# A change to a kernel

A Trainium2 kernel in Tile for eight cores. Each change is traced through the code before it is run; then its result is given, and at the end why.

## The inputs

From the reference program:

~~~python
kernel_name = 'mk_audio_tower_d1_tok_aud1d512_r4_cd9c0c'
~~~

The reference program's inputs, by name, type and shape, before any split over the cores:

~~~text
x: bfloat16 [4, 20000]
L0_tok_W: bfloat16 [48, 128]
L0_tok_b: bfloat16 [128]
L0_tok_effective_scale: bfloat16 [1]
L0_attn_q_real: bfloat16 [128]
L0_attn_q_imag: bfloat16 [128]
L0_attn_k_real: bfloat16 [128]
L0_attn_k_imag: bfloat16 [128]
L0_attn_v_real: bfloat16 [128]
L0_attn_v_imag: bfloat16 [128]
L0_ffn_W_router: bfloat16 [128, 8]
L0_ffn_W1: bfloat16 [8, 128, 512]
L0_ffn_b1: bfloat16 [8, 512]
L0_ffn_W2: bfloat16 [8, 512, 128]
L0_ffn_b2: bfloat16 [8, 128]
~~~

## The kernel

This version passes the check below. Lines that stand in the diff are not repeated here, as marked.

~~~python
import numpy as np
import ml_dtypes
import concourse.bass as bass
from concourse import mybir
F32 = mybir.dt.float32
BF16 = mybir.dt.bfloat16
ALU = mybir.AluOpType
ACT = mybir.ActivationFunctionType
AX = mybir.AxisListType
P = 104
HALF = 416
NK = 832
D = 128
E = 8
EPS = 1e-5
def input_shard_spec():
    return {"x": (("core_a", "core_b"), None)}
def _consts():
    n = np.arange(128)
# ... lines 20 to 41 stand in the diff
    a = list(ap.ap)
    return bass.AP(ap.tensor, ap.offset, [a[0], [0, n], *a[1:]])
# ... lines 44 to 347 stand in the diff
~~~

## The check

Each version is built for the chip and then run in the instruction-level simulator with its race detector on. The run must end, and the outputs must be finite and agree with the reference within bounds. A version can fail by a data race, a semaphore race, a deadlock, NaN or inf, wrong values, a read of memory that it has not written, or a refusal by the build. The simulator fills memory that was never written with NaN and refuses most reads of bytes that still belong to an earlier tile. Tile gives a tile its slot at its first write; tiles of one tag take their slots in the order in which the code first writes them, while other ready work may be reordered; a deadlock over slots is found when the kernel is built.

## Change 1, to the kernel above

~~~diff
--- before.py
+++ after.py
@@ -20,22 +20,8 @@
     th = 2 * np.pi * (np.outer(n, n) % 128) / 128
     c = np.cos(th) / np.sqrt(128)
     s = np.sin(th) / np.sqrt(128)
-    tie = np.tile(np.arange(8) * 1e-6, (128, 1))
-    return np.concatenate([np.eye(128), c, s, tie], axis=1).astype(ml_dtypes.bfloat16)
+    return np.concatenate([np.eye(128), c, s], axis=1).astype(ml_dtypes.bfloat16)
 I32 = mybir.dt.int32
-def rsqrt(v, out, x, tmp):
-    y, e, h = tmp
-    v.tensor_scalar(y.bitcast(I32), x.bitcast(I32), -0.5, 1597463007.0, ALU.mult, ALU.add)
-    if x.shape[-1] == 1:
-        v.scalar_tensor_tensor(e, y, x, y, ALU.mult, ALU.mult)
-    else:
-        v.tensor_tensor(e, y, y, ALU.mult)
-        v.tensor_tensor(e, e, x, ALU.mult)
-    v.tensor_scalar(e, e, -1.0, 1.0, ALU.mult, ALU.add)
-    v.tensor_scalar(h, e, 0.3125, 0.375, ALU.mult, ALU.add)
-    v.tensor_tensor(h, h, e, ALU.mult)
-    v.scalar_tensor_tensor(h, h, 0.5, e, ALU.add, ALU.mult)
-    v.scalar_tensor_tensor(out, h, 1.0, y, ALU.add, ALU.mult)
 def bc(ap, n):
     return bass.AP(ap.tensor, ap.offset, [*ap.ap, [0, n]])
 def bc_mid(ap, n):
@@ -44,304 +30,408 @@
 def kernel(tc, ins, outs):
     nc = tc.nc
     v, sc, te, gp = nc.vector, nc.scalar, nc.tensor, nc.gpsimd
-    x = ins["x"]
-    out = outs[0]
-    pid = nc.partition_id()
-    half = pid % 2
     with (
         tc.sbuf_pool(name="w", bufs=1) as w,
         tc.sbuf_pool(name="work", bufs=2) as wk,
         tc.sbuf_pool(name="hp", bufs=3) as hp,
-        tc.psum_pool(name="big", bufs=2) as pbig,
-        tc.psum_pool(name="sm", bufs=4) as psm,
+        tc.psum_pool(name="big", bufs=3) as pbig,
+        tc.psum_pool(name="sm", bufs=2) as psm,
+        tc.manual_schedule(),
     ):
-        xr = w.tile([P, 2, 120], BF16, name="xr")
-        x_ap = x[:, :]
+        body(tc, nc, v, sc, te, gp, ins, outs[0], w, wk, hp, pbig, psm)
+def body(tc, nc, v, sc, te, gp, ins, out, w, wk, hp, pbig, psm):
+    x = ins["x"]
+    fil_src = {nm: ins["L0_attn_" + nm][:].unsqueeze(1) for nm in
+               ["q_real", "k_real", "v_real", "q_imag", "k_imag", "v_imag"]}
+    xr = w.tile([P, 2, 120], BF16, name="xr")
+    x_ap = x[:, :]
+    nc.sync.dma_start(out=xr[:], in_=bass.AP(x_ap.tensor, x_ap.offset, [[96, P], [9984, 2], [1, 120]]))
+    cst = w.tile([128, 128 * 3], BF16, name="cst")
+    cdr = nc.inline_tensor(_consts(), name="consts_k")
+    sc.dma_start(out=cst[:], in_=cdr[:, :])
+    ident, cm, sm = cst[:, 0:128], cst[:, 128:256], cst[:, 256:384]
+    wa = w.tile([49, D], BF16, name="wa")
+    nc.sync.dma_start(out=wa[0:48, :], in_=ins["L0_tok_W"][:, :])
+    sc.dma_start(out=wa[48:49, :], in_=ins["L0_tok_b"][:].unsqueeze(0))
+    es = w.tile([P, 1], BF16, name="es")
+    gp.dma_start(out=es[:], in_=bass.AP(ins["L0_tok_effective_scale"][:].tensor, 0, [[0, P], [1, 1]]))
+    filb = w.tile([128, 6], BF16, name="filb")
+    for i, nm in enumerate(["q_real", "k_real", "v_real", "q_imag", "k_imag", "v_imag"]):
+        eng = (nc.sync, nc.sync, gp, sc, sc, gp)[i]
+        eng.dma_start(out=filb[:, i : i + 1], in_=fil_src[nm])
+    wr = w.tile([128, E], BF16, name="wr")
+    gp.dma_start(out=wr[:], in_=ins["L0_ffn_W_router"][:, :])
+    wrl = w.tile([128, E], BF16, name="wrl")
+    wr_ap = ins["L0_ffn_W_router"][:, :]
+    gp.dma_start(out=wrl[:], in_=bass.AP(wr_ap.tensor, 127 * E, [[0, 128], [1, E]]))
+    b2 = w.tile([E, D], BF16, name="b2")
+    gp.dma_start(out=b2[:], in_=ins["L0_ffn_b2"][:, :])
+    w1 = w.tile([128, E, 512], BF16, name="w1")
+    w1l = w.tile([127, E, 512], BF16, name="w1l")
+    w2 = w.tile([128, E, 4, D], BF16, name="w2")
+    w1_ap = ins["L0_ffn_W1"][:, :, :]
+    nc.sync.dma_start(out=w1[127:128, :, :], in_=ins["L0_ffn_b1"][:, :].unsqueeze(0))
+    for g in range(4):
+        es_ = slice(2 * g, 2 * g + 2)
+        nc.sync.dma_start(out=w1[0:127, es_, :], in_=w1_ap[es_, 0:127].rearrange("e c h -> c e h"))
         nc.sync.dma_start(
-            out=xr[:],
-            in_=bass.AP(x_ap.tensor, x_ap.offset, [[96, P], [9984, 2], [1, 120]]),
+            out=w1l[:, es_, :],
+            in_=bass.AP(w1_ap.tensor, 2 * g * 65536 + 127 * 512, [[0, 127], [65536, 2], [1, 512]]),
         )
-        cst = w.tile([128, 128 * 3 + 8], BF16, name="cst")
-        cdr = nc.inline_tensor(_consts(), name="consts_k")
-        nc.scalar.dma_start(out=cst[:], in_=cdr[:, :])
-        ident, cm, sm = cst[:, 0:128], cst[:, 128:256], cst[:, 256:384]
-        tie = cst[:, 384:392]
-        wa = w.tile([49, D], BF16, name="wa")
-        nc.sync.dma_start(out=wa[0:48, :], in_=ins["L0_tok_W"][:, :])
-        nc.sync.dma_start(out=wa[48:49, :], in_=ins["L0_tok_b"][:].unsqueeze(0))
-        es = w.tile([P, 1], BF16, name="es")
-        nc.scalar.dma_start(out=es[:], in_=ins["L0_tok_effective_scale"][:].unsqueeze(0).partition_broadcast(P)
-                            if False else bass.AP(ins["L0_tok_effective_scale"][:].tensor, 0, [[0, P], [1, 1]]))
-        filb = w.tile([128, 6], BF16, name="filb")
-        for i, nm in enumerate(["q_real", "k_real", "v_real", "q_imag", "k_imag", "v_imag"]):
-            eng = nc.gpsimd if i % 2 else nc.scalar
-            eng.dma_start(out=filb[:, i : i + 1], in_=ins["L0_attn_" + nm][:].unsqueeze(1))
-        wr = w.tile([128, E], BF16, name="wr")
-        nc.gpsimd.dma_start(out=wr[:], in_=ins["L0_ffn_W_router"][:, :])
-        wrl = w.tile([128, E], BF16, name="wrl")
-        wr_ap = ins["L0_ffn_W_router"][:, :]
-        nc.gpsimd.dma_start(out=wrl[:], in_=bass.AP(wr_ap.tensor, 127 * E, [[0, 128], [1, E]]))
-        b2 = w.tile([E, D], BF16, name="b2")
-        nc.gpsimd.dma_start(out=b2[:], in_=ins["L0_ffn_b2"][:, :])
-        w1 = w.tile([128, E, 512], BF16, name="w1")
-        w1l = w.tile([128, E, 512], BF16, name="w1l")
-        w2 = w.tile([128, E, 4, D], BF16, name="w2")
-        w1_ap = ins["L0_ffn_W1"][:, :, :]
-        for g in range(4):
-            es_ = slice(2 * g, 2 * g + 2)
-            nc.sync.dma_start(out=w1[:, es_, :], in_=w1_ap[es_].rearrange("e c h -> c e h"))
-            nc.sync.dma_start(
-                out=w1l[:, es_, :],
-                in_=bass.AP(w1_ap.tensor, 2 * g * 65536 + 127 * 512, [[0, 128], [65536, 2], [1, 512]]),
+    for g in range(4):
+        es_ = slice(2 * g, 2 * g + 2)
+        nc.sync.dma_start(
+            out=w2[:, es_], in_=ins["L0_ffn_W2"][:, :, :][es_].rearrange("e (k p) c -> p e k c", p=128)
+        )
+    pidt = te.partition_id() % 2
+    pidv = v.partition_id() % 2
+    fz = w.tile([128, 512], BF16, name="fz")
+    v.memset(fz[:], 0.0)
+    segT = w.tile([49, NK], BF16, name="segT")
+    v.memset(segT[:], 1.0)
+    ones = w.tile([128, 128], BF16, name="ones")
+    v.memset(ones[:], 1.0)
+    segS = w.tile([128, 896], BF16, name="segS")
+    v.memset(segS[:], 0.0)
+    bmat = w.tile([128, 128], BF16, name="bmat")
+    v.memset(bmat[:], 0.0)
+    wv = w.tile([128, D], BF16, name="wv")
+    v.memset(wv[:], 0.0)
+    vv = w.tile([128, 7, 132], BF16, name="vv")
+    v.memset(vv[:, 0:6, 128:129], 1.0)
+    v.memset(vv[:, 6, :], 0.0)
+    v.memset(vv[0:64, 6, 128:129], 1.0)
+    def warm(n, cols=512):
+        for _ in range(n):
+            f = psm.tile([128, 512], F32, name="warm", tag="sm")
+            te.matmul(f[:, 0:cols], fz[:, 0:128], fz[:, 0:cols], start=True, stop=True)
+    warm(7)
+    tt = w.tile([P, 6], F32, name="tt")
+    sc.activation(tt[:, 0:1], es[:], ACT.Tanh)
+    ps = pbig.tile([48, NK], BF16, name="pseg", tag="big")
+    for i in range(8):
+        h, j = divmod(i, 4)
+        te.transpose(ps[:, i * P : (i + 1) * P], xr[:, h, 24 * j : 24 * j + 48], ident[0:P, 0:P])
+        if i == 3:
+            sc.copy(segT[0:48, 0:HALF], ps[:, 0:HALF])
+    v.tensor_copy(segT[0:48, HALF:NK], ps[:, HALF:NK])
+    wsum = w.tile([49, 2], F32, name="wsum")
+    wmu = w.tile([49, 2], BF16, name="wmu")
+    wc = w.tile([49, D], BF16, name="wc")
+    v.tensor_reduce(wsum[:, 0:1], wa[:], AX.X, ALU.add)
+    v.tensor_scalar(wsum[:, 1:2], wsum[:, 0:1], 1.0 / D, None, ALU.mult)
+    v.tensor_copy(wmu[:, 0:1], wsum[:, 1:2])
+    v.tensor_scalar(wc[:], wa[:], wsum[:, 1:2], None, ALU.subtract)
+    v.tensor_tensor(wmu[:, 1:2], wsum[:, 1:2], wmu[:, 0:1], ALU.subtract)
+    zp = pbig.tile([P, 2, 4, D], F32, name="zp", tag="big")
+    mp = psm.tile([P, 8], F32, name="mp", tag="sm")
+    st = w.tile([P, 14, 8], F32, name="st")
+    SS, U2, MEAN2, VAR, EU, Y, A, S_, H, UN, TH, MM, R, G = (st[:, i, :] for i in range(14))
+    junk = w.tile([P, 8, D], BF16, name="junk")
+    for i in range(8):
+        h, j = divmod(i, 4)
+        seg_i = segT[:, i * P : (i + 1) * P]
+        te.matmul(zp[:, h, j, :], seg_i, wa[:], start=True, stop=True)
+        if i in (0, 2, 4, 6, 7):
+            v.scalar_tensor_tensor(junk[:, i, :], zp[:, h, j, :], 1.0, zp[:, h, j, :], ALU.mult, ALU.mult,
+                                   accum_out=SS[:, i : i + 1])
+        else:
+            sc.activation(junk[:, i, :], zp[:, h, j, :], ACT.Square, accum_out=SS[:, i : i + 1])
+    for i in range(8):
+        seg_i = segT[:, i * P : (i + 1) * P]
+        te.matmul(mp[:, i : i + 1], seg_i, wmu[:, 0:1], start=True, stop=False)
+        te.matmul(mp[:, i : i + 1], seg_i, wmu[:, 1:2], start=False, stop=True)
+    v.tensor_tensor(tt[:, 1:2], tt[:, 0:1], tt[:, 0:1], ALU.mult)
+    v.tensor_scalar(tt[:, 3:4], tt[:, 0:1], 0.0, 2.0, ALU.is_ge, ALU.mult)
+    v.tensor_scalar(tt[:, 1:2], tt[:, 1:2], 1e-30, None, ALU.max)
+    v.tensor_scalar(tt[:, 3:4], tt[:, 3:4], 1.0, None, ALU.subtract)
+    v.tensor_scalar(U2, SS, tt[:, 1:2], 1e-30, ALU.mult, ALU.max)
+    v.reciprocal(tt[:, 2:3], tt[:, 1:2])
+    v.tensor_scalar(Y.bitcast(I32), U2.bitcast(I32), -0.5, 1597463007.0, ALU.mult, ALU.add)
+    v.tensor_scalar(tt[:, 2:3], tt[:, 2:3], EPS, None, ALU.mult)
+    v.tensor_tensor(A, Y, U2, ALU.mult)
+    v.tensor_tensor(tt[:, 4:5], tt[:, 0:1], tt[:, 3:4], ALU.mult)
+    v.tensor_tensor(S_, A, Y, ALU.mult)
+    v.tensor_tensor(MEAN2, mp[:], mp[:], ALU.mult)
+    v.tensor_scalar(H, S_, 0.375, -1.25, ALU.mult, ALU.add)
+    v.scalar_tensor_tensor(VAR, SS, 1.0 / D, MEAN2, ALU.mult, ALU.subtract)
+    v.tensor_tensor(H, H, S_, ALU.mult)
+    v.tensor_scalar(EU, U2, tt[:, 2:3], None, ALU.mult)
+    v.scalar_tensor_tensor(UN, H, 1.875, A, ALU.add, ALU.mult)
+    sc.activation(TH, UN, ACT.Tanh)
+    sc.preload_act_table_set("natural_log_exp_and_others")
+    RU = G
+    v.scalar_tensor_tensor(RU, H, 1.875, Y, ALU.add, ALU.mult)
+    Y2, A2, S2, H2, VM, YM = (w.tile([P, 8], F32, name=f"ch{i}")[:] for i in range(6))
+    v.scalar_tensor_tensor(VM, TH, 0.996, VAR, ALU.min, ALU.mult)
+    v.tensor_scalar(MM, TH, 0.996, tt[:, 3:4], ALU.min, ALU.mult)
+    v.scalar_tensor_tensor(VM, TH, 0.996, VM, ALU.min, ALU.mult)
+    v.scalar_tensor_tensor(G, RU, tt[:, 4:5], MM, ALU.mult, ALU.mult)
+    v.tensor_tensor(VM, VM, EU, ALU.add)
+    v.tensor_scalar(Y2.bitcast(I32), VM.bitcast(I32), -0.5, 1597463007.0, ALU.mult, ALU.add)
+    v.tensor_tensor(A2, Y2, VM, ALU.mult)
+    v.tensor_tensor(YM, Y2, MM, ALU.mult)
+    v.tensor_tensor(S2, A2, Y2, ALU.mult)
+    v.tensor_scalar(H2, S2, 0.375, -1.25, ALU.mult, ALU.add)
+    v.tensor_tensor(H2, H2, S2, ALU.mult)
+    v.scalar_tensor_tensor(R, H2, 1.875, YM, ALU.add, ALU.mult)
+    fil = w.tile([128, 6], F32, name="fil")
+    gp.tensor_copy(fil[:], filb[:])
+    ps = psm.tile([128, 49], BF16, name="pwt", tag="sm")
+    te.transpose(ps[:], wc[:], ident[0:49, 0:49])
+    wct = w.tile([128, 49], BF16, name="wct")
+    sc.copy(wct[:], ps[:])
+    warm(3)
+    ps = psm.tile([128, 2, 49], F32, name="pcsw", tag="sm")
+    te.matmul(ps[:, 0, :], cm, wct[:], start=True, stop=True)
+    te.matmul(ps[:, 1, :], sm, wct[:], start=True, stop=True)
+    t1 = w.tile([128, 2, 49], F32, name="t1")
+    t2 = w.tile([128, 2, 49], F32, name="t2")
+    sc.copy(t1[:], ps[:])
+    sc.copy(t2[:, 0, :], ps[:, 1, :])
+    sc.mul(t2[:, 1, :], ps[:, 0, :], -1.0)
+    y = w.tile([128, 2, 3, 49], BF16, name="yfil")
+    yt = w.tile([128, 3, 2, 49], F32, name="yt")
+    for i in range(3):
+        gp.tensor_scalar(yt[:, i], t1[:], fil[:, i : i + 1], None, ALU.mult)
+        gp.scalar_tensor_tensor(y[:, :, i, :], t2[:], fil[:, 3 + i : 4 + i], yt[:, i], ALU.mult, ALU.add)
+    warm(6)
+    ps = psm.tile([128, 2, 49], F32, name="ppq", tag="sm")
+    te.matmul(ps[:], cm, y[:, 0, 0:2, :], start=True, stop=False)
+    te.matmul(ps[:], sm, y[:, 1, 0:2, :], start=False, stop=True)
+    pqk = w.tile([128, 2, 49], BF16, name="pqk")
+    sc.copy(pqk[:], ps[:])
+    ps = psm.tile([49, D], F32, name="pwv", tag="sm")
+    te.matmul(ps[:], y[:, 0, 2, :], cm, start=True, stop=False)
+    te.matmul(ps[:], y[:, 1, 2, :], sm, start=False, stop=True)
+    sc.copy(wv[0:49, :], ps[:])
+    warm(2)
+    ps = psm.tile([49, 49], F32, name="pb", tag="sm")
+    te.matmul(ps[:], pqk[:, 0, :], pqk[:, 1, :], start=True, stop=True)
+    sc.mul(bmat[0:49, 0:49], ps[:], float(1.0 / np.sqrt(128.0)))
+    warm(4)
+    wrp = w.tile([128, E], BF16, name="wrp")
+    gp.tensor_tensor(wrp[:], wr[:], wrl[:], ALU.subtract)
+    for e in range(E):
+        gp.tensor_tensor(w1[0:127, e, :], w1[0:127, e, :], w1l[:, e, :], ALU.subtract)
+    ws = w.tile([P, 2, 4, 49], BF16, name="ws")
+    xb = xr[:]
+    r4 = R.rearrange("p (h j) -> p h j", h=2)
+    sc.copy(ws[:, :, :, 48], r4)
+    ps = pbig.tile([49, NK], BF16, name="pseg2", tag="big")
+    for h in range(2):
+        xwin = bass.AP(xb.tensor, xb.offset + 120 * h, [xb.ap[0], [24, 4], [1, 48]])
+        v.tensor_tensor(ws[:, h, :, 0:48], xwin, bc(r4[:, h, :], 48), ALU.mult)
+        for j in range(4):
+            i = 4 * h + j
+            te.transpose(ps[:, i * P : (i + 1) * P], ws[:, h, j, :], ident[0:P, 0:P])
+    sc.copy(segS[0:49, 0:HALF], ps[:, 0:HALF])
+    v.tensor_copy(segS[0:49, HALF:NK], ps[:, HALF:NK])
+    v.tensor_copy(segS[0:49, NK:896], ps[:, 0:64])
+    hres = w.tile([P, 4, D], F32, name="hres")
+    v.tensor_tensor(
+        hres[:],
+        zp[:, bass.ds(pidv, 1)].rearrange("p o j d -> p (o j) d"),
+        bc(G.rearrange("p (h j) -> p h j", h=2)[:, bass.ds(pidv, 1), :].rearrange("p o j -> p (o j)"), D),
+        ALU.mult,
+    )
+    qp = psm.tile([128, HALF], F32, name="qp", tag="sm")
+    te.matmul(qp[:], bmat[:], segS[:, bass.ds(pidt * HALF, HALF)], start=True, stop=True)
+    qt = w.tile([128, HALF], BF16, name="qt")
+    sc.copy(qt[:, 0:208], qp[:, 0:208])
+    sc.copy(qt[:, 208:HALF], qp[:, 208:HALF])
+    def v_part(g):
+        vp = psm.tile([128, 4, D], F32, name="vp", tag="sm")
+        for i in range(4 if g == 0 else 3):
+            c = 4 * g + i
+            te.matmul(vp[:, i, :], segS[:, c * 128 : (c + 1) * 128], wv[:], start=True, stop=True)
+        if g == 0:
+            sc.copy(vv[:, 0:4, 0:D], vp[:])
+        else:
+            sc.copy(vv[:, 4:6, 0:D], vp[:, 0:2, :])
+            sc.copy(vv[0:64, 6, 0:D], vp[0:64, 2, :])
+    x2T = w.tile([128, 4, P], BF16, name="x2T")
+    acc = w.tile([P, 4, D], F32, name="acc")
+    sT_, pT_, op_, mv_, rs_ = {}, {}, {}, {}, {}
+    s_, dg_ = {}, {}
+    def scores(j):
+        s = s_[j] = pbig.tile([P, 2, 512], F32, name="s", tag="big")
+        for h in range(2):
+            te.matmul(s[:, h, 0:HALF], qt[:, j * P : (j + 1) * P], segS[:, h * HALF : (h + 1) * HALF],
+                      start=True, stop=True)
+    def rowmax(j):
+        nm = wk.tile([P, 1], BF16, name="nm")
+        v.tensor_reduce(nm[:], s_[j][:, :, 0:HALF], AX.XY, ALU.max, negate=True)
+        dg = dg_[j] = wk.tile([P, P], BF16, name="dg")
+        v.tensor_tensor(dg[:], ident[0:P, 0:P], bc(nm[:, 0], P), ALU.mult)
+    def scores_t(j):
+        q_j = qt[:, j * P : (j + 1) * P]
+        sT = pbig.tile([128, 2, 4, 128], F32, name="sT", tag="big")
+        pT = pT_[j] = wk.tile([128, 7, P], BF16, name="pT")
+        for b in range(2):
+            nb = 4 if b == 0 else 3
+            te.matmul(sT[:, b, 0:nb, 0:P], ones[0:P, :], bc_mid(dg_[j][:], nb), start=True, stop=True)
+            for i in range(nb):
+                c = 4 * b + i
+                te.matmul(sT[:, b, i, 0:P], segS[:, c * 128 : (c + 1) * 128], q_j, start=False, stop=True,
+                          skip_group_check=True)
+            sc.activation(pT[:, 4 * b : 4 * b + nb, :], sT[:, b, 0:nb, 0:P], ACT.Exp)
+    def pv(j):
+        op = op_[j] = psm.tile([P, 129], F32, name="op", tag="sm")
+        for c in range(7):
+            te.matmul(op[:], pT_[j][:, c, :], vv[:, c, 0:129], start=c == 0, stop=c == 6)
+    def ln_a(j):
+        op = op_[j]
+        rec = wk.tile([P, 1], F32, name="rec")
+        v.reciprocal(rec[:], op[:, 128:129])
+        v.scalar_tensor_tensor(acc[:, j, :], op[:, 0:D], rec[:, 0:1], hres[:, j, :], ALU.mult, ALU.add)
+        bn2 = wk.tile([P, 6], F32, name="bn2")
+        v.bn_stats(bn2[:], acc[:, j, :])
+        mv = mv_[j] = wk.tile([P, 2], F32, name="mv")
+        v.bn_aggr(mv[:], bn2[:])
+        ln = wk.tile([P, 1], F32, name="ln")
+        sc.activation(ln[:], mv[:, 1:2], ACT.Ln, bias=epst[:, 0:1])
+        rs = rs_[j] = wk.tile([P, 1], F32, name="rs")
+        sc.activation(rs[:], ln[:], ACT.Exp, scale=-0.5)
+    def ln_b(j):
+        x2 = wk.tile([P, D], BF16, name="x2")
+        v.tensor_scalar(x2[:], acc[:, j, :], mv_[j][:, 0:1], rs_[j][:, 0:1], ALU.subtract, ALU.mult)
+        v.memset(x2[:, 127:128], 1.0)
+        xp = psm.tile([128, P], BF16, name="xp", tag="sm")
+        te.transpose(xp[:], x2[:], ident[0:P, 0:P])
+        v.tensor_copy(x2T[:, j, :], xp[:])
+    CC = w.tile([P, 4, E], F32, name="cc")
+    ct = w.tile([E, 4, P], BF16, name="ct")
+    lg_ = {}
+    rt = w.tile([P, 6, 4, E], F32, name="rt")
+    r1 = w.tile([P, 2, 4], F32, name="r1")
+    tie = w.tile([P, E], F32, name="tie")
+    for e in range(E):
+        gp.memset(tie[:, e : e + 1], e * 1e-6)
+    epst = w.tile([P, 1], F32, name="epst")
+    gp.memset(epst[:], EPS)
+    def router_mm(g):
+        lg = lg_[g] = psm.tile([P, 2, E], F32, name="lg", tag="sm")
+        for i in range(2):
+            te.matmul(lg[:, i, :], x2T[:, 2 * g + i, :], wrp[:], start=True, stop=True)
+    def router(g):
+        js = slice(2 * g, 2 * g + 2)
+        LG, MX, DD, SEL, EX = (rt[:, i, js] for i in range(5))
+        v.tensor_tensor(LG, lg_[g][:], bc_mid(tie[:], 2), ALU.subtract)
+        for i in range(2):
+            v.max(rt[:, 1, 2 * g + i], rt[:, 0, 2 * g + i])
+        v.tensor_tensor(DD, LG, bc(MX[:, :, 0], E), ALU.subtract)
+        v.tensor_tensor(SEL, LG, bc(MX[:, :, 1], E), ALU.is_ge)
+        sc.activation(EX, DD, ACT.Exp)
+        v.tensor_tensor(EX, EX, SEL, ALU.mult)
+        v.tensor_reduce(r1[:, 0, js], EX, AX.X, ALU.add)
+        v.reciprocal(r1[:, 1, js], r1[:, 0, js])
+        v.tensor_tensor(CC[:, js], EX, bc(r1[:, 1, js], E), ALU.mult)
+    def bias2(g):
+        js = slice(2 * g, 2 * g + 2)
+        cb = wk.tile([P, 2, E], BF16, name="cb")
+        v.tensor_copy(cb[:], CC[:, js])
+        ctp = psm.tile([E, 2, P], BF16, name="ctp", tag="sm")
+        for i in range(2):
+            te.transpose(ctp[:, i, :], cb[:, i, :], ident[0:P, 0:P])
+        v.tensor_copy(ct[:, js], ctp[:])
+        bp = psm.tile([P, 2, D], F32, name="bp", tag="sm")
+        for i in range(2):
+            te.matmul(bp[:, i, :], ct[:, 2 * g + i, :], b2[:], start=True, stop=True)
+        v.tensor_tensor(acc[:, js], acc[:, js], bp[:], ALU.add)
+    fin = [w.tile([P, 2, D], BF16, name=f"fin{g}") for g in range(2)]
+    ht_ = {}
+    def ffn1(g, e, split):
+        hps = pbig.tile([128, 2, 512], F32, name="hps", tag="big")
+        ht = ht_[g, e] = hp.tile([128, 2, HALF], BF16, name="ht")
+        for k in range(4):
+            te.matmul(
+                hps[:, k // 2, (k % 2) * 208 : (k % 2) * 208 + 208],
+                w1[:, e, k * 128 : (k + 1) * 128],
+                x2T[:, 2 * g : 2 * g + 2, :],
+                start=True, stop=True,
             )
-            nc.sync.dma_start(
-                out=w2[:, es_], in_=ins["L0_ffn_W2"][:, :, :][es_].rearrange("e (k p) c -> p e k c", p=128)
+        if split:
+            sc.activation(ht[:, 0], hps[:, 0, 0:HALF], ACT.Relu)
+            v.tensor_scalar(ht[:, 1], hps[:, 1, 0:HALF], 0.0, None, ALU.max)
+        else:
+            sc.activation(ht[:], hps[:, :, 0:HALF], ACT.Relu)
+    def ffn2(g, e):
+        ht = ht_[g, e]
+        yp = psm.tile([P, 2, D], F32, name="yp", tag="sm")
+        for i in range(2):
+            for k in range(4):
+                te.matmul(
+                    yp[:, i, :],
+                    ht[:, k // 2, (k % 2) * 208 + i * P : (k % 2) * 208 + (i + 1) * P],
+                    w2[:, e, k, :],
+                    start=k == 0, stop=k == 3,
+                )
+        for i in range(2):
+            j = 2 * g + i
+            v.scalar_tensor_tensor(
+                fin[g][:, i, :] if e == E - 1 else acc[:, j, :],
+                yp[:, i, :], CC[:, j, e : e + 1], acc[:, j, :], ALU.mult, ALU.add,
             )
-        nc.sync.dma_start(out=w1[127:128, :, :], in_=ins["L0_ffn_b1"][:, :].unsqueeze(0))
-        ones = w.tile([128, 128], BF16, name="ones")
-        gp.memset(ones[:], 1.0)
-        segT = w.tile([49, NK], BF16, name="segT")
-        gp.memset(segT[:], 1.0)
-        segS = w.tile([128, 896], BF16, name="segS")
-        gp.memset(segS[:], 0.0)
-        bmat = w.tile([128, 128], BF16, name="bmat")
-        gp.memset(bmat[:], 0.0)
-        vv = w.tile([128, 7, 132], BF16, name="vv")
-        gp.memset(vv[:, 0:6, 128:129], 1.0)
-        gp.memset(vv[:, 6, :], 0.0)
-        gp.memset(vv[0:64, 6, 128:129], 1.0)
-        fil = w.tile([128, 6], F32, name="fil")
-        v.tensor_copy(fil[:], filb[:])
-        wsum = w.tile([49, 1], F32, name="wsum")
-        v.tensor_reduce(wsum[:], wa[:], AX.X, ALU.add)
-        v.tensor_scalar(wsum[:], wsum[:], 1.0 / D, None, ALU.mult)
-        wc = w.tile([49, D], BF16, name="wc")
-        v.tensor_scalar(wc[:], wa[:], wsum[:, 0:1], None, ALU.subtract)
-        ps = psm.tile([128, 49], BF16, name="pwt", tag="sm")
-        te.transpose(ps[:], wc[:], ident[0:49, 0:49])
-        wct = w.tile([128, 49], BF16, name="wct")
-        v.tensor_copy(wct[:], ps[:])
-        ps = psm.tile([128, 2, 49], F32, name="pcsw", tag="sm")
-        te.matmul(ps[:, 0, :], cm, wct[:], start=True, stop=True)
-        te.matmul(ps[:, 1, :], sm, wct[:], start=True, stop=True)
-        t1 = w.tile([128, 2, 49], F32, name="t1")
-        t2 = w.tile([128, 2, 49], F32, name="t2")
-        v.tensor_copy(t1[:], ps[:])
-        v.tensor_copy(t2[:, 0, :], ps[:, 1, :])
-        v.tensor_scalar(t2[:, 1, :], ps[:, 0, :], -1.0, None, ALU.mult)
-        y = w.tile([128, 2, 3, 49], BF16, name="yfil")
-        yt = w.tile([128, 3, 2, 49], F32, name="yt")
-        for i in range(3):
-            v.tensor_scalar(yt[:, i], t1[:], fil[:, i : i + 1], None, ALU.mult)
-            v.scalar_tensor_tensor(y[:, :, i, :], t2[:], fil[:, 3 + i : 4 + i], yt[:, i], ALU.mult, ALU.add)
-        ps = psm.tile([128, 2, 49], F32, name="ppq", tag="sm")
-        te.matmul(ps[:], cm, y[:, 0, 0:2, :], start=True, stop=False)
-        te.matmul(ps[:], sm, y[:, 1, 0:2, :], start=False, stop=True)
-        pqk = w.tile([128, 2, 49], BF16, name="pqk")
-        v.tensor_copy(pqk[:], ps[:])
-        ps = psm.tile([49, 49], F32, name="pb", tag="sm")
-        te.matmul(ps[:], pqk[:, 0, :], pqk[:, 1, :], start=True, stop=True)
-        v.tensor_scalar(bmat[0:49, 0:49], ps[:], float(1.0 / np.sqrt(128.0)), None, ALU.mult)
-        ps = psm.tile([49, D], F32, name="pwv", tag="sm")
-        te.matmul(ps[:], y[:, 0, 2, :], cm, start=True, stop=False)
-        te.matmul(ps[:], y[:, 1, 2, :], sm, start=False, stop=True)
-        wv = w.tile([128, D], BF16, name="wv")
-        gp.memset(wv[:], 0.0)
-        v.tensor_copy(wv[0:49, :], ps[:])
-        tt = w.tile([P, 4], F32, name="tt")
-        sc.activation(tt[:, 0:1], es[:], ACT.Tanh)
-        v.tensor_tensor(tt[:, 1:2], tt[:, 0:1], tt[:, 0:1], ALU.mult)
-        v.reciprocal(tt[:, 2:3], tt[:, 1:2])
-        v.tensor_scalar(tt[:, 2:3], tt[:, 2:3], EPS, None, ALU.mult)
-        v.tensor_scalar(tt[:, 3:4], tt[:, 0:1], 0.0, 2.0, ALU.is_ge, ALU.mult)
-        v.tensor_scalar(tt[:, 3:4], tt[:, 3:4], 1.0, None, ALU.subtract)
-        wrp = w.tile([128, E], BF16, name="wrp")
-        v.tensor_tensor(wrp[:], wr[:], wrl[:], ALU.subtract)
-        for e in range(E):
-            eng = gp if e % 2 else v
-            eng.tensor_tensor(w1[0:127, e, :], w1[0:127, e, :], w1l[0:127, e, :], ALU.subtract)
-        ps = psm.tile([48, NK], BF16, name="pseg", tag="sm")
-        for i in range(8):
-            h, j = divmod(i, 4)
-            te.transpose(ps[:, i * P : (i + 1) * P], xr[:, h, 24 * j : 24 * j + 48], ident[0:P, 0:P])
-        v.tensor_copy(segT[0:48, :], ps[:])
-        zp = pbig.tile([P, 2, 4, D], F32, name="zp", tag="big")
-        for i in range(8):
-            h, j = divmod(i, 4)
-            te.matmul(zp[:, h, j, :], segT[:, i * P : (i + 1) * P], wa[:], start=True, stop=True)
-        bn = w.tile([P, 8, 6], F32, name="bn")
-        for i in range(8):
-            h, j = divmod(i, 4)
-            v.bn_stats(bn[:, i, :], zp[:, h, j, :])
-        st = w.tile([P, 18, 8], F32, name="st")
-        S1, M2, SQ, SS, U2, UN, TH, MEAN2, VAR, IM2, WW, R, G, RU, MM, T0, T1_, T2_ = (st[:, i, :] for i in range(18))
-        TMP = (T0, T1_, T2_)
-        sq = w.tile([P, 8, 2], F32, name="sq")
-        mm = bn[:, :, 1:6:3]
-        v.tensor_tensor(sq[:], mm, mm, ALU.mult)
-        v.tensor_tensor(M2, bn[:, :, 2], bn[:, :, 5], ALU.add)
-        v.tensor_tensor(SQ, sq[:, :, 0], sq[:, :, 1], ALU.add)
-        v.scalar_tensor_tensor(SS, SQ, 64.0, M2, ALU.mult, ALU.add)
-        v.tensor_scalar(U2, SS, tt[:, 1:2], 1e-30, ALU.mult, ALU.max)
-        rsqrt(v, RU, U2, TMP)
-        v.tensor_tensor(UN, U2, RU, ALU.mult)
-        sc.activation(TH, UN, ACT.Tanh)
-        v.tensor_tensor(S1, bn[:, :, 1], bn[:, :, 4], ALU.add)
-        v.scalar_tensor_tensor(MEAN2, S1, 0.25, S1, ALU.mult, ALU.mult)
-        v.scalar_tensor_tensor(VAR, SS, 1.0 / D, MEAN2, ALU.mult, ALU.subtract)
-        v.tensor_scalar(MM, TH, 0.996, None, ALU.min)
-        v.tensor_tensor(IM2, MM, MM, ALU.mult)
-        v.reciprocal(IM2, IM2)
-        v.tensor_tensor(WW, U2, IM2, ALU.mult)
-        v.scalar_tensor_tensor(WW, WW, tt[:, 2:3], VAR, ALU.mult, ALU.add)
-        rsqrt(v, R, WW, TMP)
-        v.tensor_scalar(R, R, tt[:, 3:4], None, ALU.mult)
-        ws = w.tile([P, 2, 4, 49], BF16, name="ws")
-        xb = xr[:]
-        xwin = bass.AP(xb.tensor, xb.offset, [xb.ap[0], [120, 2], [24, 4], [1, 48]])
-        r4 = R.rearrange("p (h j) -> p h j", h=2)
-        v.tensor_tensor(ws[:, :, :, 0:48], xwin, bc(r4, 48), ALU.mult)
-        v.tensor_copy(ws[:, :, :, 48], r4)
-        ps = psm.tile([49, NK], BF16, name="pseg2", tag="sm")
-        for i in range(8):
-            h, j = divmod(i, 4)
-            te.transpose(ps[:, i * P : (i + 1) * P], ws[:, h, j, :], ident[0:P, 0:P])
-        v.tensor_copy(segS[0:49, 0:NK], ps[:])
-        v.tensor_copy(segS[0:49, NK:896], ps[:, 0:64])
-        v.scalar_tensor_tensor(G, RU, tt[:, 0:1], MM, ALU.mult, ALU.mult)
-        hres = w.tile([P, 4, D], F32, name="hres")
-        pidv = nc.vector.partition_id() % 2
-        v.tensor_tensor(
-            hres[:],
-            zp[:, bass.ds(pidv, 1)].rearrange("p o j d -> p (o j) d"),
-            bc(G.rearrange("p (h j) -> p h j", h=2)[:, bass.ds(pidv, 1), :].rearrange("p o j -> p (o j)"), D),
-            ALU.mult,
-        )
-        qp = psm.tile([128, HALF], F32, name="qp", tag="sm")
-        pidt = nc.tensor.partition_id() % 2
-        te.matmul(qp[:], bmat[:], segS[:, bass.ds(pidt * HALF, HALF)], start=True, stop=True)
-        qt = w.tile([128, HALF], BF16, name="qt")
-        sc.copy(qt[:], qp[:])
+    scores(0)
+    rowmax(0)
+    scores(1)
+    v_part(0)
+    scores_t(0)
+    rowmax(1)
+    v_part(1)
+    scores(2)
+    scores_t(1)
+    rowmax(2)
+    pv(0)
+    ln_a(0)
+    scores(3)
+    scores_t(2)
+    ln_b(0)
+    rowmax(3)
+    pv(1)
+    ln_a(1)
+    ln_b(1)
+    scores_t(3)
+    router_mm(0)
+    ffn1(0, 0, False)
+    pv(2)
+    router(0)
+    ffn1(0, 1, False)
+    ln_a(2)
+    pv(3)
+    ffn1(0, 2, False)
+    ln_b(2)
+    ffn2(0, 0)
+    ln_a(3)
+    ffn1(0, 3, False)
+    ln_b(3)
+    ffn2(0, 1)
+    router_mm(1)
+    ffn1(0, 4, True)
+    bias2(0)
+    ffn2(0, 2)
+    router(1)
+    every = w.tile([P, 2, 8, 2 * D], BF16, name="every")
+    o = out[:, :, :].rearrange("b (h p j) d -> p (b h) (j d)", h=2, j=4)
+    def item(n):
+        return n // E, n % E
+    for n in range(5, 16):
+        g, e = item(n)
+        ffn1(g, e, e in (2, 5, 7))
+        if n == 11:
+            bias2(1)
+        ffn2(*item(n - 2))
+        if n == 9:
+            pass
+    with tc.collective(replica_groups=[list(range(8))], shared_outs=[every[:]], sems=2) as cc:
+        recv = cc.sems
         for g in range(2):
-            nch = 4 if g == 0 else 3
-            vp = psm.tile([128, 4, D], F32, name="vp", tag="sm")
-            for i in range(nch):
-                c = 4 * g + i
-                te.matmul(vp[:, i, :], segS[:, c * 128 : (c + 1) * 128], wv[:], start=True, stop=True)
-            if g == 0:
-                sc.copy(vv[:, 0:4, 0:D], vp[:])
-            else:
-                sc.copy(vv[:, 4:6, 0:D], vp[:, 0:2, :])
-                sc.copy(vv[0:64, 6, 0:D], vp[0:64, 2, :])
-        x2T = w.tile([128, 4, P], BF16, name="x2T")
-        acc = w.tile([P, 4, D], F32, name="acc")
-        lgp = None
-        for j in range(4):
-            q_j = qt[:, j * P : (j + 1) * P]
-            s = pbig.tile([P, 2, 512], F32, name="s", tag="big")
-            for h in range(2):
-                te.matmul(s[:, h, 0:HALF], q_j, segS[:, h * HALF : (h + 1) * HALF], start=True, stop=True)
-            nm = wk.tile([P, 1], BF16, name="nm")
-            v.tensor_reduce(nm[:], s[:, :, 0:HALF], AX.XY, ALU.max, negate=True)
-            nmf = wk.tile([P, 1], F32, name="nmf")
-            v.tensor_copy(nmf[:], nm[:])
-            dg = wk.tile([P, P], BF16, name="dg")
-            v.tensor_scalar(dg[:], ident[0:P, 0:P], nmf[:, 0:1], None, ALU.mult)
-            sT = pbig.tile([128, 2, 4, 128], F32, name="sT", tag="big")
-            pT = wk.tile([128, 7, P], BF16, name="pT")
-            for b in range(2):
-                nb = 4 if b == 0 else 3
-                te.matmul(sT[:, b, 0:nb, 0:P], ones[0:P, :], bc_mid(dg[:], nb), start=True, stop=True)
-                for i in range(nb):
-                    c = 4 * b + i
-                    te.matmul(sT[:, b, i, 0:P], segS[:, c * 128 : (c + 1) * 128], q_j, start=False, stop=True, skip_group_check=True)
-                sc.activation(pT[:, 4 * b : 4 * b + nb, :], sT[:, b, 0:nb, 0:P], ACT.Exp)
-            op = psm.tile([P, 129], F32, name="op", tag="sm")
-            for c in range(7):
-                te.matmul(op[:], pT[:, c, :], vv[:, c, 0:129], start=c == 0, stop=c == 6)
-            rec = wk.tile([P, 1], F32, name="rec")
-            v.reciprocal(rec[:], op[:, 128:129])
-            v.scalar_tensor_tensor(acc[:, j, :], op[:, 0:D], rec[:, 0:1], hres[:, j, :], ALU.mult, ALU.add)
-            bn2 = wk.tile([P, 6], F32, name="bn2")
-            v.bn_stats(bn2[:], acc[:, j, :])
-            mv = wk.tile([P, 2], F32, name="mv")
-            v.bn_aggr(mv[:], bn2[:])
-            rs = wk.tile([P, 1], F32, name="rs")
-            ve = wk.tile([P, 4], F32, name="ve")
-            v.tensor_scalar(ve[:, 0:1], mv[:, 1:2], EPS, None, ALU.add)
-            rsqrt(v, rs[:], ve[:, 0:1], (ve[:, 1:2], ve[:, 2:3], ve[:, 3:4]))
-            x2 = wk.tile([P, D], BF16, name="x2")
-            v.tensor_scalar(x2[:], acc[:, j, :], mv[:, 0:1], rs[:, 0:1], ALU.subtract, ALU.mult)
-            v.memset(x2[:, 127:128], 1.0)
-            xp = psm.tile([128, P], BF16, name="xp", tag="sm")
-            te.transpose(xp[:], x2[:], ident[0:P, 0:P])
-            v.tensor_copy(x2T[:, j, :], xp[:])
-        lg = psm.tile([P, 4, E], F32, name="lg", tag="sm")
-        for j in range(4):
-            te.matmul(lg[:, j, :], x2T[:, j, :], wrp[:], start=True, stop=True)
-        rt = w.tile([P, 5, 4, E], F32, name="rt")
-        LG, DD, EQ, SEL, CC = (rt[:, i] for i in range(5))
-        r1 = w.tile([P, 4, 4], F32, name="r1")
-        v.tensor_tensor(LG, lg[:], bc_mid(tie[0:P, :], 4), ALU.subtract)
-        v.tensor_reduce(r1[:, 0, :], LG, AX.X, ALU.max)
-        v.tensor_tensor(DD, LG, bc(r1[:, 0, :], E), ALU.subtract)
-        v.tensor_scalar(EQ, DD, 0.0, -1e30, ALU.is_ge, ALU.mult)
-        v.tensor_tensor(EQ, EQ, DD, ALU.add)
-        v.tensor_reduce(r1[:, 1, :], EQ, AX.X, ALU.max)
-        v.tensor_tensor(SEL, DD, bc(r1[:, 1, :], E), ALU.is_ge)
-        sc.activation(CC, DD, ACT.Exp)
-        v.tensor_tensor(CC, CC, SEL, ALU.mult)
-        v.tensor_reduce(r1[:, 2, :], CC, AX.X, ALU.add)
-        v.reciprocal(r1[:, 3, :], r1[:, 2, :])
-        v.tensor_tensor(CC, CC, bc(r1[:, 3, :], E), ALU.mult)
-        cb = w.tile([P, 4, E], BF16, name="cb")
-        v.tensor_copy(cb[:], CC)
-        ctp = psm.tile([E, 4, P], BF16, name="ctp", tag="sm")
-        for j in range(4):
-            te.transpose(ctp[:, j, :], cb[:, j, :], ident[0:P, 0:P])
-        ct = w.tile([E, 4, P], BF16, name="ct")
-        v.tensor_copy(ct[:], ctp[:])
-        bp = psm.tile([P, 4, D], F32, name="bp", tag="sm")
-        for j in range(4):
-            te.matmul(bp[:, j, :], ct[:, j, :], b2[:], start=True, stop=True)
-        v.tensor_tensor(acc[:], acc[:], bp[:], ALU.add)
-        fin = w.tile([P, 4, D], BF16, name="fin")
-        for g in range(2):
-            for e in range(E):
-                hps = pbig.tile([128, 2, 512], F32, name="hps", tag="big")
-                for k in range(4):
-                    te.matmul(
-                        hps[:, k // 2, (k % 2) * 208 : (k % 2) * 208 + 208],
-                        w1[:, e, k * 128 : (k + 1) * 128],
-                        x2T[:, 2 * g : 2 * g + 2, :],
-                        start=True, stop=True,
-                    )
-                ht = hp.tile([128, 2, HALF], BF16, name="ht")
-                if e % 2 == 0 or e == 5:
-                    sc.activation(ht[:], hps[:, :, 0:HALF], ACT.Relu)
-                else:
-                    v.tensor_scalar(ht[:], hps[:, :, 0:HALF], 0.0, None, ALU.max)
-                yp = psm.tile([P, 2, D], F32, name="yp", tag="sm")
-                for i in range(2):
-                    for k in range(4):
-                        te.matmul(
-                            yp[:, i, :],
-                            ht[:, k // 2, (k % 2) * 208 + i * P : (k % 2) * 208 + (i + 1) * P],
-                            w2[:, e, k, :],
-                            start=k == 0, stop=k == 3,
-                        )
-                for i in range(2):
-                    j = 2 * g + i
-                    v.scalar_tensor_tensor(
-                        fin[:, j, :] if e == E - 1 else acc[:, j, :],
-                        yp[:, i, :], CC[:, j, e : e + 1], acc[:, j, :], ALU.mult, ALU.add,
-                    )
-        every = w.tile([P, 8, 4 * D], BF16, name="every")
-        with tc.collective(replica_groups=[list(range(8))], shared_outs=[every[:]], sems=1) as cc:
-            (recv,) = cc.sems
+            if g == 1:
+                ffn2(*item(14))
+                ffn2(*item(15))
             inc = cc.remote_dma_broadcast_einops(
-                every[:], fin[:].rearrange("p j d -> p (j d)"), remote_sem=recv, repeat="R p f -> S p R f"
+                every[:, g], fin[g][:].rearrange("p j d -> p (j d)"), remote_sem=recv[g], repeat="R p f -> S p R f"
             )
-            cc.wait_inc(recv, inc, acquire=[every[:]])
-        o = out[:, :, :].rearrange("b (h p j) d -> p (b h) (j d)", h=2, j=4)
-        nc.sync.dma_start(out=o, in_=every[:])
+            cc.wait_inc(recv[g], inc, acquire=[every[:, g]])
+            nc.sync.dma_start(out=o[:, :, 2 * D * g : 2 * D * (g + 1)], in_=every[:, g])
~~~

### Trace

1. The hunks in order.
   - `_consts` drops `tie`, and the `rsqrt` helper goes.
   - The pools become `big` bufs=3 and `sm` bufs=2, under `tc.manual_schedule()`.
   - Loads move to other queues. `w1l` becomes 127 partitions, and `w1[127]` is loaded first.
   - `warm` matmuls on `fz` are added.
   - Statistics now come from `accum_out` and an `mp` matmul instead of `bn_stats`.
   - The inverse roots are written inline, and filter work moves to ScalarE and GpSimd.
   - Attention is split into `scores`, `rowmax`, `scores_t`, `pv`, `ln_a` and `ln_b`.
   - The router uses `v.max`, and the FFN is pipelined two items deep.
   - The broadcast is split in two, with `sems=2`.

2. PSUM space. `zp`, `s`, `sT` and `hps` each take 4096 B, two banks, so `big` takes 3·2 = 6 banks. `sm` tiles reach at most 2048 B (`vp`, `bp` at 1024 B, `warm`), so 2 banks. The total is 8 of 8. `pseg` is 832·2 = 1664 B and stays in one bank.

3. Can `big` block under fixed order? First writes run pseg, zp, pseg2, s0, s1, sT0, s2, sT1, s3, sT2, sT3, hps.
   - s0 needs one of the three, and pseg was read by the `segT` copies long before.
   - s1 needs zp or pseg2. Both were read before `scores(0)`, by `hres` and the `segS` copies.
   - s2 follows `rowmax(0)` and sT1 follows `rowmax(1)`. s3 follows the Exp of sT0, and sT3 follows `rowmax(3)`.
   - Every release precedes its taker in code order.

4. Can `sm` block with two slots? `mp` is held until `MEAN2`, and no other `sm` tile is written in between. `lg` for group 0 is held across `pv(2)`, which takes the other slot; `router(0)` then frees `lg` and `ln_a(2)` frees op2. op3 is held while `xp` of `ln_b(2)` and then `yp` of `ffn2(0, 0)` come. A strict rotation would make `yp` wait for `ln_a(3)`, which sits behind the update of `yp` on VectorE. But slots come from a free pool: `xp` was freed by `v.tensor_copy(x2T[:, j, :], xp[:])`, so `yp` takes that slot. The same holds with lg1 live: ctp, bp and yp follow one another in the other slot.

5. Work tiles. pT2 is written after `pv(0)` and pT3 after `pv(1)`. dg2 comes after `scores_t(1)`, when dg0 is finished. For `ht` with bufs=3, items 0, 1 and 2 are written, `ffn2(0,0)` frees one, and item 3 comes. In the loop at n=5, items 3 and 4 are live and 5 takes the third. At n=10, 8 and 9 are live. At n=15, 13 and 14 are live, 15 is written and 13 is freed. Nothing waits on later code.

6. Do all reads have writers? `wa` rows 0-48 are loaded. `segT` row 48 keeps 1.0 from the memset. `wv`, `bmat` and `segS` are zeroed in full. `w1[0:127]` and `w1[127:128]` are both loaded, and `w1l` is read over 127 rows only. `vv` columns 0 to 128 are written for chunk 6 on all rows by `v.memset(vv[:, 6, :], 0.0)`. `epst` and `tie` are filled before `ln_a` and `router` are called. `rt` index 1 is filled by `v.max`.

7. Statistics algebra. S = U2·Y², H = (0.375S−1.25)S, and (H+1.875)·Y is a third-order step to rsqrt(U2); with A = Y·U2 in place of Y it is the square root. The old R was sign·rsqrt(U2·eps/(t²m²)+VAR), which equals sign·m·rsqrt(U2·eps/t²+m²·VAR). `VM` and `YM` build exactly this, with `MM` carrying the sign. `G` uses tt4 = t·sign times the signed `MM`, and the signs cancel. Overwriting `RU` as `G` is an elementwise in-place write. `mp` sums a bf16 mean and its bf16 residue, a fair fp32 mean.

8. Are the operands of these operations legal? `v.scalar_tensor_tensor(junk[:, i, :], zp[:, h, j, :], 1.0, zp[:, h, j, :], ...)` takes both tensor inputs from PSUM, and so does `v.tensor_tensor(MEAN2, mp[:], mp[:], ALU.mult)`. The Trainium skill's PSUM page says a VectorE instruction may take only one such input, and that the chip reads the second as zeros and reports no error. On silicon, SS for i = 0, 2, 4, 6 and 7 would be 0, and so would MEAN2. This is a real hardware fault. The page names no refusal in the back end for it. The check here is the simulator, and none of its listed behaviours covers this rule. The question stays partly open: if it were modelled, U2 would fall to 1e-30 and the values would be wrong.

9. Accumulation bits. Each `mp` column starts with `start=True` and is closed by the next matmul before another column starts, so the bank-wide clear spoils no open group. In `scores_t` the diagonal matmul starts bank b and the chunk matmuls add on the same columns and 128 partitions. In `yp` the i=0 group closes before i=1 starts. Transposes have even counts except pwt, whose trailing half-word nobody reads.

10. Bank conflicts. ScalarE copies half of `pseg` between transposes into the same bank, and `zp` is read by two engines while matmuls go on. Tile orders same-bank pairs within a tensor. The split ReLU reads bank 0 on ScalarE and bank 1 on VectorE.

11. Softmax and router. `dg` is ident times the negated max, as before, now through a zero-step broadcast of `nm`. `v.max` sorts eight values; columns 0 and 1 give the top two, and SEL tests `>=` against the second on the same LG. The bias add of `bias2(1)` at n=11 comes before the final e=7 update, so its place in the sum is harmless. LayerNorm uses exp(−0.5·ln(var+eps)), which equals rsqrt; both functions share the preloaded set.

12. GpSimd only touches SBUF: its computations write `fil`, `yt`, `y`, `wrp`, `w1`, `tie` and `epst`. Its PSUM copies `t1` and `t2` were moved to ScalarE.

13. Collective. For g=0, `fin[0]` is complete after item 7 at n=9. Semaphore `recv[0]` gets only the first broadcast and `recv[1]` the second, so neither wait can be met by the other. The DMA of `every[:, 0]` reads bytes disjoint from those the second broadcast writes. Output columns 256g to 256g+255 match j = 2g and 2g+1. The last `ffn2` call, item 15, fills `fin[1]` before its broadcast.

14. Weighing. Slots, ordering, coverage and algebra all close. The riskiest new access in ordering terms is `yp` beside a live op3, closed by the release of `xp`. The one doubt of substance is the pair of double-PSUM reads in step 8. That would give wrong values, or a refusal if the builder tests it; the printed lines show no such test. The forecast is a pass in this simulator, held with limited confidence, though the code would not be right on the chip.

Verdict before the run: it passes the check (chance of passing: 60 in 100).

### Result

The version was refused by the build.

~~~text
AssertionError: scalar_tensor_tensor: in0 and in1 cannot both be in PSUM; an instruction reads at most one non-scalar input from PSUM (copy one to SBUF first)
~~~

## Trying a fix

Step 8 found it: the refused `scalar_tensor_tensor` takes `zp[:, h, j, :]` as in0 and in1, both in PSUM. The `MEAN2` product of `mp[:]` with itself breaks the same rule. Each needs one factor in SBUF; an fp32 copy keeps the values and the split over engines.

~~~diff
--- before.py
+++ after.py
@@ -129,4 +129,5 @@
     SS, U2, MEAN2, VAR, EU, Y, A, S_, H, UN, TH, MM, R, G = (st[:, i, :] for i in range(14))
     junk = w.tile([P, 8, D], BF16, name="junk")
+    zc = w.tile([P, 8, D], F32, name="zc")
     for i in range(8):
         h, j = divmod(i, 4)
@@ -134,5 +135,6 @@
         te.matmul(zp[:, h, j, :], seg_i, wa[:], start=True, stop=True)
         if i in (0, 2, 4, 6, 7):
-            v.scalar_tensor_tensor(junk[:, i, :], zp[:, h, j, :], 1.0, zp[:, h, j, :], ALU.mult, ALU.mult,
+            v.tensor_copy(zc[:, i, :], zp[:, h, j, :])
+            v.scalar_tensor_tensor(junk[:, i, :], zp[:, h, j, :], 1.0, zc[:, i, :], ALU.mult, ALU.mult,
                                    accum_out=SS[:, i : i + 1])
         else:
@@ -153,5 +155,6 @@
     v.tensor_tensor(tt[:, 4:5], tt[:, 0:1], tt[:, 3:4], ALU.mult)
     v.tensor_tensor(S_, A, Y, ALU.mult)
-    v.tensor_tensor(MEAN2, mp[:], mp[:], ALU.mult)
+    v.tensor_copy(MEAN2, mp[:])
+    v.tensor_tensor(MEAN2, MEAN2, MEAN2, ALU.mult)
     v.tensor_scalar(H, S_, 0.375, -1.25, ALU.mult, ALU.add)
     v.scalar_tensor_tensor(VAR, SS, 1.0 / D, MEAN2, ALU.mult, ALU.subtract)
~~~

Both products now read at most one tensor from PSUM, and the copies are exact fp32. `zc` adds 8·128·4 = 4096 B per partition of SBUF, for which there is room; PSUM stays at 8 banks. `MEAN2` is squared in place, element by element. The remaining risk is a fault that the refusal hid, above all `yp` beside the live op3 and `lg` with only two `sm` slots. A pass is more likely than not. Chance of passing: 80 in 100.

The patched version was refused by the build.

~~~text
ValueError: I-308: Engine Pool is invalid for TensorScalarPtr instruction. Must be DVE. A scalar_tensor_tensor runs only on the Vector engine (DVE), and the compiler refuses the program. Use nc.vector.scalar_tensor_tensor
~~~

### A second try, on top of the first

The PSUM refusal is gone, and another fault that it hid now shows. The message says that a `scalar_tensor_tensor` was put on Pool and that it runs only on the Vector engine. The change moved the filter work off VectorE, and in the loop over three filters it calls `gp.scalar_tensor_tensor(y[:, :, i, :], t2[:], ...)`. It is the only such call on `gp` among the printed lines. The `gp.tensor_scalar` before it writes `yt` in the same loop, is traced first and is not what the message names. A repair can issue the multiply and add from VectorE, where this step stood before the change; `yt`, `fil`, `wrp` and the `w1` subtractions can stay on GpSimd. Splitting the step into two Pool operations would add an intermediate.

~~~diff
--- before.py
+++ after.py
@@ -198,5 +198,5 @@
     for i in range(3):
         gp.tensor_scalar(yt[:, i], t1[:], fil[:, i : i + 1], None, ALU.mult)
-        gp.scalar_tensor_tensor(y[:, :, i, :], t2[:], fil[:, 3 + i : 4 + i], yt[:, i], ALU.mult, ALU.add)
+        v.scalar_tensor_tensor(y[:, :, i, :], t2[:], fil[:, 3 + i : 4 + i], yt[:, i], ALU.mult, ALU.add)
     warm(6)
     ps = psm.tile([128, 2, 49], F32, name="ppq", tag="sm")
~~~

The three calls now run on the engine that the message names, with all operands in SBUF, and Tile makes them wait for `yt` from GpSimd and `t2` from ScalarE. Both come earlier in code, so the fixed order gains no cycle. No tile and no PSUM bank is added. What remains is a fault still hidden: another refusal, or the two `sm` slots around the live op3. That keeps the forecast below certainty. Chance of passing: 79 in 100.

The patched version passed the check.

The run confirms both operand fixes and the move to VectorE together; no run tested the `MEAN2` hunk alone, and the patched version was not run on a chip. The patch cures the faults. It gives up three filter operations on GpSimd and adds six VectorE copies and 4096 B per partition for `zc`, while the split of the squares between the engines stays. No other printed place needs mending.

## Why change 1 failed

The first rule stands in the Trainium skill's PSUM page and in the message: a VectorE instruction takes at most one tensor input from PSUM, and one tile named twice is two inputs. Before the change `v.bn_stats` read each block of `zp` as its one tensor input and wrote the statistics to the SBUF tile `bn`; the product `v.tensor_tensor(sq[:], mm, mm, ALU.mult)` then read only `bn`, and there was no `mp`.

The second rule is the build's own: the fused `scalar_tensor_tensor` belongs to VectorE alone, even when all its operands are in SBUF. Before the change the filter loop called it on `v`.

On a chip. The build refuses this version, so no program exists and nothing reaches a chip.

The trace in hindsight. Step 8 quoted both faulty lines and the rule, then left the question "partly open" because the check was the simulator and "none of its listed behaviours covers this rule". Step 14 added that "the printed lines show no such test" and turned that into a pass. The check's own description lists a refusal by the build as a way to fail. The printed code settled the operands: `zp` is allocated from `pbig`, `mp` from `psm`, and each stands as both inputs. No loop or schedule was needed. Step 8's fallback was also a failure, wrong values, so a pass was the one result that the cited rule did not support.

Step 12 missed the second fault. It asked only whether GpSimd touches PSUM, and listed `y` among its tiles without asking whether the operation that writes `y` exists on that engine. It is also wrong on a side point: the PSUM copies into `t1` and `t2` were VectorE's before the change, not GpSimd's. The space total of step 2 and the slot orders of steps 3 and 4 hold, and the patched version builds and passes with them.

To carry over. When a VectorE instruction reads PSUM, count its tensor inputs there, the same tile named twice counting as two and a `[P, 1]` pointer scalar not counting; more than one should be forecast as a failure, except in the `MATCH_VALUE_LOAD` + `FIND_INDEX_8` and `MATCH_VALUE_LOAD` + `MATCH_REPLACE_8` pairs, whose inputs do not count. When it moves an operation to another engine, ask whether that engine has the operation, not only whether it can reach the memory.
